# A change to a kernel

A Trainium2 kernel in Tile. Each change is traced through the code before it is run; then its result is given, and at the end why.

## The inputs

The reference program's inputs, by name, type and shape:

~~~text
x: float32 [2708, 128]
adj: float32 [2708, 2708]
L0_gnn_W: float32 [128, 128]
L0_gnn_b: float32 [128]
L1_gnn_Wq: float32 [1024, 128]
L1_gnn_Wk: float32 [1024, 128]
L1_gnn_Wv: float32 [1024, 128]
L1_gnn_Wo: float32 [128, 1024]
L2_gnn_W_n: float32 [128, 128]
L2_gnn_b_n: float32 [128]
L2_gnn_W_c: float32 [128, 128]
L2_gnn_b_c: float32 [128]
L2_gnn_gamma: float32 [128]
L2_gnn_beta: float32 [128]
L3_gnn_weight: float32 [128, 128]
L3_gnn_bias: float32 [128]
L3_gnn_w1: float32 [128, 256]
L3_gnn_b1: float32 [128]
~~~

## The kernel

This version passes the check below. Parts that the changes do not touch are left out, as marked.

~~~python
# ... lines 1 to 4 stand in the diff
from concourse.masks import make_identity
from concourse._compat import with_exitstack
FP = mybir.dt.float32
AF = mybir.ActivationFunctionType
ALU = mybir.AluOpType
AX = mybir.AxisListType
PSUM = bass.MemoryType.PSUM
DRAM = bass.MemoryType.DRAM
P = 128
BK = 512
HEAD = 8
GRP = 4
SLOT = 32
KS = 16
ROOM = (16, 9, 8, 7, 7, 7, 6, 6, 6, 5, 5, 5, 5, 4, 4, 4, 4, 3, 3, 3, 2, 2)
# ... lines 20 to 26 left out
C1, C2, C3, C4, C5 = (
    c * ALPHA**n
    for n, c in enumerate((2.6071958561, 3.3987033779, 2.9538204677, 1.9332496968, 1.0), 1)
# ... lines 30 to 56 left out
):
    nc = tc.nc
    N, C = x.shape
# ... lines 60 to 63 left out
    NG = C // GRP
    rows = _cuts(N, P)
    NT = len(rows)
    NF = N // P
    REM = N - NF * P
# ... lines 69 to 73 left out
    const = ctx.enter_context(tc.tile_pool(name="const", bufs=1))
    keep = ctx.enter_context(tc.tile_pool(name="keep", bufs=1))
    dram = ctx.enter_context(tc.tile_pool(name="dram", bufs=1, space=DRAM))
    ident = const.tile([P, P], FP, name="ident")
    make_identity(nc, ident)
    ones = const.tile([P, P], FP, name="ones")
    nc.gpsimd.memset(ones, 1.0)
# ... lines 81 to 90 left out
    for t, (r0, _) in enumerate(rows):
# ... lines 92 to 96 left out
    list_d = dram.tile([N, REC], I32, name="list_d")
# ... lines 98 to 102 left out
    def neighbours(t, sz, a):
# ... lines 104 to 113 left out
        nc.scalar.activation(
            a[:sz], a[:sz], AF.Relu, scale=-1.0, accum_out=below[:sz, t : t + 1]
        )
        yield
    def load_rows(eng, dst, src):
        if NF:
            eng.dma_start(dst[:, :NF], src[: NF * P].rearrange("(t p) c -> p t c", p=P))
        if REM:
            eng.dma_start(dst[:REM, NF], src[NF * P :])
    def store_rows(eng, dst, src):
        if NF:
            eng.dma_start(dst[: NF * P].rearrange("(t p) c -> p t c", p=P), src[:, :NF])
        if REM:
            eng.dma_start(dst[NF * P :], src[:REM, NF])
    load_rows(nc.sync, x_sb, x)
# ... lines 129 to 151 left out
    def norm_relu(pool, ps, name):
# ... lines 153 to 156 left out
        for t, (_, sz) in enumerate(rows):
# ... lines 158 to 163 left out
        for t, (_, sz) in enumerate(rows):
            nc.vector.tensor_scalar(
                h[:sz, t], x_sb[:sz, t], mv[:sz, t, 0:1], rstd[:sz, t : t + 1],
                ALU.subtract, ALU.mult,
            )
            nc.scalar.activation(h[:sz, t], h[:sz, t], AF.Relu)
        for t0, tw in _cuts(NT, 4):
            pt = ps.tile([P, BK], FP, name="ln_ps", tag="tr")
            s0 = rows[t0][0]
            w = rows[t0 + tw - 1][0] + rows[t0 + tw - 1][1] - s0
            for t in range(tw):
                sz = rows[t0 + t][1]
                nc.tensor.transpose(
                    pt[:, t * P : t * P + sz], h[:sz, t0 + t], ident[:sz, :sz]
                )
            nc.vector.tensor_copy(hT[:, s0 : s0 + w], pt[:, :w])
        return h, hT
    with ExitStack() as ph:
        lp = ph.enter_context(tc.tile_pool(name="l0", bufs=1))
# ... lines 183 to 185 left out
        ps = ph.enter_context(tc.tile_pool(name="l0_ps", bufs=3, space=PSUM))
# ... lines 187 to 196 left out
        def turned(t, a, both):
            sz = rows[t][1]
            at = tp.tile([P, NT, P], FP, name="a_tr")
            for m0, mw in _cuts(NT, 4):
                pt = ps.tile([P, 4, P], FP, name="a_ps", tag="tr")
                whole = sum(rows[m0 + m][1] == P for m in range(mw))
                for m in range(mw):
                    c0, cw = rows[m0 + m]
                    nc.tensor.transpose(pt[:cw, m, :sz], a[:sz, c0 : c0 + cw], ident[:sz, :sz])
                if whole:
                    if both and (m0 // 4) % 2:
                        nc.vector.tensor_copy(at[:, m0 : m0 + whole, :sz], pt[:, :whole, :sz])
                    else:
                        nc.scalar.copy(at[:, m0 : m0 + whole, :sz], pt[:, :whole, :sz])
                if whole < mw:
                    nc.scalar.copy(at[:REM, NF, :sz], pt[:REM, whole, :sz])
# ... lines 213 to 218 left out
        with tc.manual_schedule():
            nat = [rows_of_adj(t) for t in range(2)]
            for t, (_, sz) in enumerate(rows):
# ... lines 222 to 226 left out
            nc.vector.reciprocal(rstd, rstd)
            for t0, tw in _cuts(NT, 4):
                pt = ps.tile([P, BK], FP, name="ln_ps", tag="tr")
                s0 = rows[t0][0]
                w = rows[t0 + tw - 1][0] + rows[t0 + tw - 1][1] - s0
                for t in range(t0, t0 + tw):
                    sz = rows[t][1]
                    h = hp.tile([P, C], FP, name="h_0", bufs=6)
                    nc.vector.tensor_scalar(
                        h[:sz], x_sb[:sz, t], mv[:sz, t, 0:1], rstd[:sz, t : t + 1],
                        ALU.subtract, ALU.mult,
                    )
                    nc.scalar.activation(h[:sz], h[:sz], AF.Relu)
                    o = (t - t0) * P
                    nc.tensor.transpose(pt[:, o : o + sz], h[:sz], ident[:sz, :sz])
                nc.scalar.copy(hT[:, s0 : s0 + w], pt[:, :w])
            for t, (r0, sz) in enumerate(rows):
                pf = pm.tile([P, C], FP, name="fc_ps", tag="mm")
                nc.tensor.matmul(pf[:sz], hT[:, r0 : r0 + sz], w0_sb, start=True, stop=False)
                nc.tensor.matmul(pf[:sz], ones[0:1, :sz], b0_sb, start=False, stop=True)
                nc.scalar.copy(fc[:sz, t], pf[:sz])
# ... lines 248 to 251 left out
            def products(n):
                for _ in range(min(n, len(ready))):
                    t, m = ready.pop(0)
# ... lines 255 to 264 left out
            for t, (r0, sz) in enumerate(rows):
                if t + 2 < NT:
                    nat.append(rows_of_adj(t + 2))
                a = nat[t]
                nc.vector.reduce_sum(deg[:sz, t : t + 1], a[:sz], axis=AX.X)
# ... lines 270 to 272 left out
                nc.vector.reciprocal(d, d)
# ... lines 274 to 281 left out
            for t in range(STAY):
                nc.vector.scalar_tensor_tensor(
                    x_sb[:, t], sums0[t // 4][:, t % 4], dinv[:, t : t + 1], x_sb[:, t],
                    ALU.mult, ALU.add,
                )
            def product(t):
                sz = rows[t][1]
                at = there.pop(t)
                po = pm.tile([P, C], FP, name="l0_o", tag="mm")
                for m, (_, mz) in enumerate(rows):
# ... lines 292 to 294 left out
                nc.vector.scalar_tensor_tensor(
                    x_sb[:sz, t], po[:sz], dinv[:sz, t : t + 1], x_sb[:sz, t],
                    ALU.mult, ALU.add,
                )
            for t in range(STAY, NT):
                if t + 2 < NT:
                    nat.append(rows_of_adj(t + 2))
                there[t] = turned(t, nat[t - STAY], True)
                if t > STAY:
                    product(t - 1)
            product(NT - 1)
    VW = HEAD + 1
    QKV = 3 * HEAD + 1
    q_at, k_at, v_at = (slice(i * HEAD, (i + 1) * HEAD) for i in range(3))
    qkv_c = dram.tile([P, N + 1, QKV], FP, name="qkv_c")
# ... lines 310 to 316 stand in the diff
        if sh + n <= P:
            return [(0, n, sh, r)]
        return [(0, P - sh, sh, r), (P - sh, n, 0, r + 1)]
    def from_heads(eng, dst, src, d, t0, nt, n=P):
        for p0, p1, c, r in runs(d, t0, n):
            eng.dma_start(dst[p0:p1], src[c : c + p1 - p0, r : r + nt])
    def to_heads(eng, dst, src, d, t0, nt, n=P):
        for p0, p1, c, r in runs(d, t0, n):
            eng.dma_start(dst[c : c + p1 - p0, r : r + nt], src[p0:p1])
    top = keep.tile([P, 4], FP, name="top")
    most2 = keep.tile([P, 2, C], FP, name="most2")
    x1_d = dram.tile([N, C], FP, name="x1_d")
    store_rows(nc.sync, x1_d, x_sb)
    with ExitStack() as ph:
        lp = ph.enter_context(tc.tile_pool(name="l1p", bufs=1))
        wk_pool = ph.enter_context(tc.tile_pool(name="l1w", bufs=2))
        op = ph.enter_context(tc.tile_pool(name="l1o", bufs=2))
        ps = ph.enter_context(tc.tile_pool(name="l1p_ps", bufs=2, space=PSUM))
        pm = ph.enter_context(tc.tile_pool(name="l1p_pm", bufs=6, space=PSUM))
        def by_head(src, name):
# ... lines 337 to 339 left out
            for i0, iw in _cuts(KC, 4):
# ... lines 341 to 343 left out
                c0, cw = i0 * P // HEAD, iw * P // HEAD
                nc.vector.tensor_copy(
                    dst[:, :, c0 : c0 + cw],
# ... lines 347 to 349 left out
        wT = [
            by_head(w, f"wT{i}")
            for i, w in enumerate((wq, wk, wv))
        ]
        _, hT = norm_relu(lp, ps, "1")
# ... lines 355 to 357 left out
        for c0, cw in cols:
            ot = op.tile([P, BK, QKV], FP, name="qkv")
            nc.gpsimd.memset(ot[:, :, 3 * HEAD :], 1.0)
            for i in range(3):
                for e in range(HEAD):
                    pq = pm.tile([P, BK], FP, name="qkv_ps", tag="mm")
                    nc.tensor.matmul(
                        pq[:, :cw], wT[i][:, e], hT[:, c0 : c0 + cw], start=True, stop=True
                    )
                    scale = (C**-0.5, 1.0, 1.0)[i]
                    to = ot[:, :cw, i * HEAD + e]
                    if e % 2:
                        nc.scalar.mul(to, pq[:, :cw], scale)
                    else:
                        nc.vector.tensor_scalar_mul(to, pq[:, :cw], scale)
            nc.sync.dma_start(qkv_c[:, c0 : c0 + cw], ot[:, :cw])
    def load_wo(lp, wk_pool, ps, tag):
# ... lines 375 to 377 left out
        woT = lp.tile([P, HEAD, C], FP, name="woT")
        for k0, kw in _cuts(HEAD, 4):
            pt = ps.tile([P, 4, C], FP, name="wo_ps", tag="tr")
            for k in range(kw):
                nc.tensor.transpose(pt[:, k], wo_h[:, k0 + k], ident)
            nc.vector.tensor_copy(woT[:, k0 : k0 + kw], pt[:, :kw])
        return woT
    def project_out(op, ps, woT, t):
        r0, sz = rows[t]
# ... lines 387 to 393 stand in the diff
                nc.tensor.matmul(
                    po[:sz], o[:, :sz, k], woT[:, k], start=k == k0, stop=k == k0 + kw - 1
# ... lines 396 to 402 stand in the diff
        big = ph.enter_context(tc.tile_pool(name="l1_big", bufs=3))
        tm = ph.enter_context(tc.tile_pool(name="l1_tm", bufs=2))
        sm = ph.enter_context(tc.tile_pool(name="l1_sm", bufs=2))
        fp = ph.enter_context(tc.tile_pool(name="l1_f", bufs=2))
        yp = ph.enter_context(tc.tile_pool(name="l1_y", bufs=2))
        ftp = ph.enter_context(tc.tile_pool(name="l1_ft", bufs=8))
        ps_t = ph.enter_context(tc.tile_pool(name="l1_pst", bufs=2, space=PSUM))
        ps_m = ph.enter_context(tc.tile_pool(name="l1_psm", bufs=1, space=PSUM))
        ps_g = ph.enter_context(tc.tile_pool(name="l1_psg", bufs=2, space=PSUM))
        ps_q = ph.enter_context(tc.tile_pool(name="l1_psq", bufs=1, space=PSUM))
        cw = lp.tile([P, NT, KS], FP, name="c_w")
        B_W = 29
        def features(mul, k, b, f, kp=None):
            n, T = k.shape[:2]
            kp = k if kp is None else kp
# ... lines 418 to 422 left out
            nc.scalar.copy(b[:, :, 1:9], k)
            nc.scalar.copy(f[:, :, :8], k)
# ... lines 425 to 430 left out
            for a in range(2):
                mul(
                    crs[:, :, :, 2 * a : 2 * a + 2],
                    kh[:, :, :, 2:4],
                    ks[:, :, :, a : a + 1].to_broadcast([n, T, 2, 2]),
                )
            o = 8
            for h in range(2):
                mul(
                    f[:, :, o : o + 16].rearrange("p t (a b) -> p t a b", a=4),
                    kh[:, :, h, :, None].to_broadcast([n, T, 4, 4]),
                    inn[:, :, h, None, :4].to_broadcast([n, T, 4, 4]),
# ... lines 443 to 445 left out
            for a in range(2):
                mul(
                    three[:, :, :, a],
                    kh[:, :, :, 2 - 2 * a : 4 - 2 * a],
                    inn[:, :, :, 4 + a : 5 + a].to_broadcast([n, T, 2, 2]),
                )
            o += 8
            for src, w in ((inn, 6), (crs, 4)):
                for h in range(2):
                    mul(
                        f[:, :, o : o + 4 * w].rearrange("p t (a b) -> p t a b", a=w),
                        src[:, :, h, :, None].to_broadcast([n, T, w, 4]),
                        kh[:, :, 1 - h, None, :].to_broadcast([n, T, w, 4]),
# ... lines 459 to 461 left out
        def weights():
            W = lp.tile([P, B_ALL], FP, name="W")
            two = sm.tile([P, 1, HEAD], FP, name="w_k")
            nc.vector.tensor_scalar_add(
                two.rearrange("p o (c w) -> p (o c) w", w=2),
                ident[:, :4, None].to_broadcast([P, 4, 2]),
                1.0,
            )
            b = sm.tile([P, 1, B_W], FP, name="w_b")
            f = sm.tile([P, 1, F_ALL], FP, name="w_f")
            nc.vector.memset(b, 1.0)
            features(lambda o, x, y: nc.vector.tensor_tensor(o, x, y, ALU.mult), two, b, f)
            pt = ps_t.tile([P, BK], FP, name="w_t", tag="tr")
            nc.tensor.transpose(pt[:, :4], f[:4, 0], ident[:4, :4])
            y = sm.tile([P, 4], FP, name="w_y")
            nc.vector.tensor_copy(y, pt[:, :4])
            a = sm.tile([P, 4], FP, name="w_a")
            u = sm.tile([P, 4], FP, name="w_u")
            nc.vector.tensor_scalar(a, y, 1.5, None, ALU.is_gt)
            for low in (3.0, 6.0):
                nc.vector.tensor_scalar(u, y, low, None, ALU.is_gt)
                nc.vector.tensor_tensor(a, a, u, ALU.add)
            nc.vector.tensor_tensor(u, a, a, ALU.mult)
            nc.vector.tensor_tensor(u, u, a, ALU.subtract)
            d = sm.tile([P, 1], FP, name="w_d")
            nc.vector.reduce_sum(d, u, axis=AX.X)
            nc.vector.tensor_scalar(u, a, 4.0, 2.0, ALU.mult, ALU.add)
            nc.vector.tensor_tensor(u, u, d.to_broadcast([P, 4]), ALU.add)
            nc.vector.reciprocal(u, u)
            nc.vector.tensor_scalar_mul(u, u, 20.0 * C5)
            for h in range(2):
                o = 9 + 6 * h
                nc.vector.tensor_copy(
                    W[:, o : o + 4].rearrange("p (c w) -> p c w", w=2),
                    u[:, 2 * h : 2 * h + 2, None].to_broadcast([P, 2, 2]),
# ... lines 497 to 500 left out
            r = sm.tile([1, F_ALL], FP, name="w_r")
# ... lines 502 to 510 left out
            pt = ps_t.tile([P, BK], FP, name="w_t", tag="tr")
            nc.tensor.matmul(pt[:, :1], r, ones[0:1, 0:1], start=True, stop=True)
            m = sm.tile([P, 1], FP, name="w_m")
            nc.vector.tensor_copy(m, pt[:, :1])
            nc.vector.tensor_scalar_mul(W, W, m)
            nc.vector.memset(W[:8, 0:1], C1)
            nc.vector.memset(W[:8, 1:9], C2)
            nc.vector.memset(W[:8, 9:], 0.0)
            return W
        def prepare(g, got):
# ... lines 521 to 527 stand in the diff
                nc.gpsimd.tensor_tensor(sq, raw[:, :, :, at], raw[:, :, :, at], ALU.mult)
                yield
                n2 = sm.tile([P, GRP, NT], FP, name="n2")
                nc.vector.reduce_sum(n2, sq, axis=AX.X)
                nc.vector.tensor_reduce(
                    most2[:, e, g * GRP : (g + 1) * GRP], n2, axis=AX.X, op=ALU.max
# ... lines 534 to 550 stand in the diff
            yield
        def sums(g, ro):
            vs = got[g][1]
# ... lines 554 to 564 stand in the diff
                from_heads(nc.sync, raw[:, i], qkv_c, g * GRP + i, 0, NT)
            yield "loaded"
            kv = lp.tile([P, NT, GRP, 2, HEAD], FP, name="n_kv", tag="n_kv")
            qn = lp.tile([P, NT, GRP, HEAD], FP, name="n_q")
            for dst, src in (
                (kv[:, :, :, 0], k_at),
                (kv[:, :, :, 1], v_at),
                (qn, q_at),
            ):
# ... lines 574 to 576 left out
            hs = slice(g * GRP, (g + 1) * GRP)
            store_rows(
                nc.sync,
                kv_n[:, hs].rearrange("n i k -> n (i k)"),
                kv.rearrange("p t i e k -> p t (i e k)"),
            )
            store_rows(
                nc.sync, q_n[:, hs].rearrange("n i k -> n (i k)"), qn.rearrange("p t i k -> p t (i k)")
            )
            yield
        def search(t):
# ... lines 588 to 590 left out
            yield "loaded"
            yield from neighbours(t, sz, a)
        def ahead(gens):
            gens = list(gens)
            next(gens[0])
            yield
            for a, b in zip(gens, gens[1:] + [None]):
                for n, _ in enumerate(a):
                    yield
                    if n == 0 and b is not None:
                        next(b)
                        yield
        def in_order():
            B = KS + 1
            cnt = sm.tile([P, NT], FP, name="s_cnt")
            on = lp.tile([P, NT, KS], FP, name="s_on", tag="r_on")
            nc.vector.tensor_scalar(on, nval, 0.0, None, ALU.is_gt)
            nc.vector.reduce_sum(cnt, on, axis=AX.X)
            ki = tm.tile([P, B, NT], I32, name="s_ki", tag="tmp")
            nc.gpsimd.iota(ki, pattern=[[-1, B], [0, NT]], base=KS, channel_multiplier=0)
            ui = tm.tile([P, P], I32, name="s_ui", tag="c_q")
            nc.gpsimd.iota(ui, pattern=[[1, P]], base=0, channel_multiplier=-1)
            yield
            up = tm.tile([P, P], FP, name="s_up", tag="c_q")
            nc.vector.tensor_copy(up, ui)
            nc.vector.tensor_scalar(up, up, 0.0, None, ALU.is_gt)
            is_in = tm.tile([P, B, NT], FP, name="s_in", tag="tmp")
            nc.vector.tensor_copy(is_in, ki)
            nc.vector.tensor_tensor(
                is_in, is_in, cnt[:, None].to_broadcast([P, B, NT]), ALU.is_equal
# ... lines 621 to 623 left out
            W = B * NT
            pt = ps_t.tile([P, BK], FP, name="s_tot", tag="tr")
            nc.tensor.matmul(pt[:, :W], ones, flat_in, start=True, stop=True)
            acc = [big.tile([P, W], FP, name=f"s_acc{i}", tag="big") for i in range(2)]
            nc.vector.memset(acc[0][:, :1], 0.0)
            nc.vector.tensor_copy(acc[0][:, 1:], pt[:, : W - 1])
            pt = ps_t.tile([P, BK], FP, name="s_pre", tag="tr")
# ... lines 631 to 634 left out
            a, b = acc
            w = 1
            while w < W:
                nc.vector.tensor_copy(b[:, :w], a[:, :w])
                nc.vector.tensor_tensor(b[:, w:], a[:, w:], a[:, : W - w], ALU.add)
# ... lines 640 to 642 left out
            nc.vector.tensor_tensor(a, a, pre, ALU.add)
            nc.vector.tensor_tensor(a, a, flat_in, ALU.mult)
            place = sm.tile([P, NT], FP, name="s_place")
            nc.vector.reduce_sum(
                place, a.rearrange("p (b t) -> p t b", t=NT), axis=AX.X
            )
            at = sm.tile([P, NT], I32, name="s_at")
            nc.vector.tensor_copy(at, place)
            yield
            for t, (_, sz) in enumerate(rows):
                nc.gpsimd.indirect_dma_start(
                    out=list_d,
                    out_offset=bass.IndirectOffsetOnAxis(ap=at[:sz, t : t + 1], axis=0),
# ... lines 656 to 660 left out
            load_rows(nc.sync, srt, list_d)
            for _ in range(4):
# ... lines 663 to 665 left out
            for t, room in enumerate(ROOM):
# ... lines 667 to 669 left out
            nc.vector.tensor_reduce(
                full, over.rearrange("p t k -> p (t k)"), axis=AX.X, op=ALU.max
            )
            yield
        S = 2
        def from_neighbours():
            nc.scalar.activation(cw, s_val, AF.Exp, scale=2.0)
            yield
            yield
            nc.vector.tensor_scalar_add(cw, cw, -1.0)
            todo = [(t, s0, w) for t in range(NT) for s0, w in _cuts(ROOM[t], S)]
            qs, kvs, cs, accs = {}, {}, {}, {}
            done = []
            def load(b):
                t, s0, w = todo[b]
                r0, sz = rows[t]
                if s0 == 0:
                    qs[t] = tm.tile([P, C, HEAD], FP, name="c_q", tag="c_q")
                    nc.gpsimd.indirect_dma_start(
# ... lines 689 to 691 left out
                        in_offset=bass.IndirectOffsetOnAxis(ap=s_row[:sz, t], axis=0),
                    )
                kvs[b] = big.tile([P, S, C, 2, HEAD], FP, name="c_kv", tag="big")
                for e in range(w):
                    nc.gpsimd.indirect_dma_start(
# ... lines 697 to 699 left out
                        in_offset=bass.IndirectOffsetOnAxis(
                            ap=s_nbr[:sz, t, s0 + e : s0 + e + 1], axis=0
                        ),
                    )
            def logits(b):
                t, s0, w = todo[b]
                sz = rows[t][1]
                cs[b] = sm.tile([P, S, C], FP, name="c_c")
                for e in range(w):
                    z = tm.tile([P, C, HEAD], FP, name="c_z", tag="tmp")
                    nc.vector.tensor_tensor(
                        z[:sz], kvs[b][:sz, e, :, 0], qs[t][:sz], ALU.mult
                    )
# ... lines 713 to 753 stand in the diff
                while done:
                    t = done.pop()
                    sz = rows[t][1]
                    nc.gpsimd.indirect_dma_start(
                        out=more_n.rearrange("n c k -> n (c k)"),
                        out_offset=bass.IndirectOffsetOnAxis(ap=s_row[:sz, t], axis=0),
                        in_=accs.pop(t)[:sz].rearrange("p c k -> p (c k)"),
# ... lines 761 to 766 stand in the diff
                    load(b + 1)
                    yield
                if b < len(todo):
                    yield from logits(b)
                store()
# ... lines 772 to 818 stand in the diff
            while gens:
                for gen in list(gens):
                    try:
                        next(gen)
                        yield
                    except StopIteration:
                        gens.remove(gen)
# ... lines 826 to 832 stand in the diff
            while done <= need:
# ... lines 834 to 851 stand in the diff
        bqs = [lp.tile([P, NT, B_W], FP, name=f"bq{i}") for i in range(2)]
        for b in bks + bqs:
            nc.gpsimd.memset(b, 1.0)
        def mul_v(o, x, y):
            nc.vector.tensor_tensor(o, x, y, ALU.mult)
        def mul_g(o, x, y):
            nc.gpsimd.tensor_tensor(o, x, y, ALU.mult)
        got = []
        fks, ys, fqs, fts, pms, mws, ros = {}, {}, {}, {}, {}, {}, {}
        def keys(d, h):
            t0, t1 = parts[h]
            T = t1 - t0
            raw = got[d // GRP][0][:, d % GRP, t0:t1]
# ... lines 865 to 867 left out
            y = ys[d, h] = yp.tile([P, TM, VW, B_ALL], FP, name="y")
            mul_g(
                y[:, :T],
                b[:, :T, None, :B_ALL].to_broadcast([P, T, VW, B_ALL]),
                raw[:, :, 2 * HEAD :, None].to_broadcast([P, T, VW, B_ALL]),
            )
        def queries(d):
# ... lines 875 to 878 left out
            nc.scalar.copy(kp, k)
            features(mul_v, k, bqs[d % 2], fqs[d], kp)
        def moments(d, h, n0, n1):
            if d not in pms:
                pms[d] = ps_m.tile([P, BK], FP, name="m_ps")
            for t in range(*parts[h])[n0:n1]:
                sz, m = rows[t][1], t - parts[h][0]
                nc.tensor.matmul(
                    pms[d][:, : B_ALL * VW],
# ... lines 888 to 892 left out
        def weighted(d):
            mws[d] = sm.tile([P, VW, B_ALL], FP, name="mw")
            nc.vector.tensor_tensor(
                mws[d],
                pms.pop(d)[:, : B_ALL * VW].rearrange("p (k b) -> p k b", k=VW),
                W[:, None].to_broadcast([P, VW, B_ALL]),
                ALU.mult,
            )
        chunks = [(h, a, min(4, b - a)) for h, (b0, b1) in enumerate(parts)
                  for a, b in [(x, b1) for x in range(b0, b1, 4)]]
        NCH = len(chunks)
        def turn(d, c):
            h, t0, n = chunks[c]
            pt = ps_t.tile([P, 4, P], FP, name="f_ps", tag="tr")
            for m in range(n):
                nc.tensor.transpose(pt[:, m], fqs[d][:, t0 + m], ident)
            fts[d, c] = ftp.tile([P, 4, P], FP, name="fT")
            nc.scalar.copy(fts[d, c][:, :n], pt[:, :n])
        def evaluate(d, c):
            h, t0, n = chunks[c]
            g, i = d // GRP, d % GRP
            if g not in ros:
                ros[g] = kp.tile([P, NT, GRP, VW], FP, name="o_raw")
            pg = ps_g.tile([P, 4, BK // 2], FP, name="g_ps")
            ft = fts.pop((d, c))
            for m in range(n):
                nc.tensor.matmul(
                    pg[:, m, : B_ALL * VW],
# ... lines 921 to 925 left out
            z = tm.tile([P, 4, VW, B_ALL], FP, name="z")
            nc.vector.tensor_tensor(
                z[:, :n],
                pg[:, :n, : B_ALL * VW].rearrange("p t (k b) -> p t k b", k=VW),
                bqs[d % 2][:, t0 : t0 + n, None, :B_ALL].to_broadcast([P, n, VW, B_ALL]),
                ALU.mult,
            )
            nc.vector.reduce_sum(
                ros[g][:, t0 : t0 + n, i],
                z[:, :n],
                axis=AX.X,
            )
        with tc.manual_schedule():
# ... lines 939 to 944 stand in the diff
                while len(got) <= d // GRP:
                    run(soon.pop(0))
                keys(d, h)
                if (d % GRP, h) == (0, 0) and d // GRP + 1 < NG:
                    soon.append(prepare(d // GRP + 1, got))
            begin(0, 0)
            begin(0, 1)
            queries(0)
            for c in range(NCH):
# ... lines 954 to 961 left out
            for d in range(D):
                for c in range(NCH):
# ... lines 964 to 966 left out
                    if c == per:
                        begin(d + 2, 0)
                    if d + 1 < D:
                        moments(d + 1, h, at * step_n, (at + 1) * step_n)
                        if c == NCH - 1:
                            weighted(d + 1)
                    evaluate(d, c)
                    if d + 1 < D:
# ... lines 975 to 995 stand in the diff
        g_l = ph.enter_context(tc.tile_pool(name="l1g_l", bufs=1, space=PSUM))
        g_t = ph.enter_context(tc.tile_pool(name="l1g_t", bufs=1, space=PSUM))
        g_o = ph.enter_context(tc.tile_pool(name="l1g_o", bufs=1, space=PSUM))
        q_f = dram.tile([N, P, HEAD], FP, name="q_f")
        k_f = dram.tile([N, P, HEAD], FP, name="k_f")
        v_f = dram.tile([N, P, VW], FP, name="v_f")
        o_f = dram.tile([N, P, HEAD], FP, name="o_f")
        nc.vector.memset(top, 0.0)
        p2 = gp.tile([C, 2], FP, name="p2")
        for e in range(2):
            pt = g_t.tile([P, BK], FP, name="g_tr", tag="tr")
            nc.tensor.transpose(pt[:C, :P], most2[:, e], ident)
            nc.vector.tensor_reduce(p2[:, e : e + 1], pt[:C, :P], axis=AX.X, op=ALU.max)
        nc.vector.tensor_tensor(top[:, 0:1], p2[:, 0:1], p2[:, 1:2], ALU.mult)
        nc.vector.tensor_tensor(top[:, 1:2], p2[:, 0:1], p2[:, 1:2], ALU.max)
        nc.vector.tensor_reduce(top[:, 2:3], nval, axis=AX.XY, op=ALU.max)
        nc.vector.tensor_reduce(top[:, 3:4], nval, axis=AX.XY, op=ALU.min)
        nc.vector.tensor_scalar_mul(top[:, 3:4], top[:, 3:4], -1.0)
        low = gp.tile([P, 1], FP, name="low")
        nc.vector.tensor_reduce(low, below, axis=AX.X, op=ALU.max)
        nc.vector.tensor_tensor(top[:, 3:4], top[:, 3:4], low, ALU.max)
        nc.vector.tensor_tensor(top[:, 3:4], top[:, 3:4], full, ALU.max)
        pt = g_t.tile([P, BK], FP, name="g_tr", tag="tr")
        nc.tensor.transpose(pt[:4, :P], top, ident)
        t4 = gp.tile([4, 1], FP, name="top4")
        nc.vector.tensor_reduce(t4, pt[:4, :P], axis=AX.X, op=ALU.max)
        pt = g_t.tile([P, BK], FP, name="g_tr", tag="tr")
# ... lines 1023 to 1029 left out
        nc.vector.tensor_tensor(bnd[:, 4:5], bnd[:, 4:5], bnd[:, 2:3], ALU.mult)
        nc.vector.tensor_scalar(bnd[:, 1:2], bnd[:, 1:2], MOST**2, None, ALU.is_le)
        nc.vector.tensor_tensor(bnd[:, 4:5], bnd[:, 4:5], bnd[:, 1:2], ALU.mult)
        nc.vector.tensor_scalar(bnd[:, 5:6], bnd[:, 3:4], 0.0, None, ALU.is_le)
        nc.vector.tensor_scalar(ovf, bnd[:, 5:6], -1.0, 1.0, ALU.mult, ALU.add)
        pt = g_t.tile([P, BK], FP, name="g_tr", tag="tr")
        nc.tensor.matmul(pt[:, :1], ones[0:1], bnd[:, 5:6], start=True, stop=True)
        nc.vector.tensor_copy(few, pt[:, :1])
        nc.vector.tensor_tensor(bnd[:, 4:5], bnd[:, 4:5], bnd[:, 5:6], ALU.mult)
        flag = gp.tile([1, 2], I32, name="flag")
        nc.vector.tensor_scalar(flag[:, 0:1], bnd[:, 4:5], -1.0, 1.0, ALU.mult, ALU.add)
        nc.vector.tensor_scalar(
            flag[:, 1:2], bnd[:, 4:5], -float(C), float(C), ALU.mult, ALU.add
# ... lines 1043 to 1053 left out
        def flat(src):
            return src.rearrange("r c h -> (r c) h")
        with tc.For_i(0, heads) as d:
            nat = []
            for src in (q_f, k_f, v_f):
                a = gp.tile([P, NT, src.shape[2]], FP, name=f"g_nat{len(nat)}")
                f = flat(src)[bass.ds(d * N, N)]
                load_rows(nc.sync, a, f)
                nat.append(a)
            q, k, v = nat
            kT = gp.tile([HEAD, N], FP, name="g_kT")
            for t, (r0, sz) in enumerate(rows):
# ... lines 1066 to 1069 left out
            for t, (r0, sz) in enumerate(rows):
# ... lines 1071 to 1077 left out
                for c, (c0, cw) in enumerate(cols):
                    nc.tensor.matmul(
                        pl[:sz, c, :cw], qT[:, :sz], kT[:, c0 : c0 + cw], start=True, stop=True
                    )
                    nc.vector.scalar_tensor_tensor(
                        an[:sz, c0 : c0 + cw],
                        pl[:sz, c, :cw],
                        0.5,
                        an[:sz, c0 : c0 + cw],
                        ALU.mult,
                        ALU.add,
                    )
                mx = gw.tile([P, 1], FP, name="g_mx")
                nc.vector.tensor_reduce(mx[:sz], an[:sz], axis=AX.X, op=ALU.max)
                nc.vector.tensor_scalar_mul(mx[:sz], mx[:sz], -2.0)
                nc.scalar.activation(an[:sz], an[:sz], AF.Exp, bias=mx[:sz], scale=2.0)
                po = g_o.tile([P, VW], FP, name="g_acc")
                for m, (m0, mz) in enumerate(rows):
# ... lines 1096 to 1104 left out
                rs = gw.tile([P, 1], FP, name="g_rs")
                nc.vector.reciprocal(rs[:sz], po[:sz, HEAD:])
                nc.vector.tensor_scalar_mul(o[:sz, t], po[:sz, :HEAD], rs[:sz])
            store_rows(nc.sync, flat(o_f)[bass.ds(d * N, N)], o)
        with tc.For_i(0, once):
            for r0, sz in rows:
                b = gw.tile([P, P, HEAD], FP, name="bounce", tag="b")
                nc.sync.dma_start(b[:, :sz], o_f[r0 : r0 + sz].rearrange("r c h -> c r h"))
                nc.sync.dma_start(o_c[:, r0 : r0 + sz], b[:, :sz])
            load_rows(nc.sync, x_sb, x1_d)
            woT = load_wo(gp, gp, g_t, "wo")
            for t in range(NT):
                for _ in project_out(gw, g_t, woT, t):
                    pass
    with ExitStack() as ph:
        lp = ph.enter_context(tc.tile_pool(name="l2", bufs=1))
        wk_pool = ph.enter_context(tc.tile_pool(name="l2w", bufs=2))
        ap = ph.enter_context(tc.tile_pool(name="l2_adj", bufs=4))
        ps = ph.enter_context(tc.tile_pool(name="l2_ps", bufs=2, space=PSUM))
# ... lines 1124 to 1129 left out
        nc.vector.tensor_tensor(bias, bias, bc_sb, ALU.add)
# ... lines 1131 to 1133 left out
        nc.vector.tensor_tensor(di, di, deg, ALU.add)
        nc.vector.reciprocal(di, di)
        diB = lp.tile([P, N], FP, name="diB")
        for t, (r0, sz) in enumerate(rows):
# ... lines 1138 to 1140 left out
            nc.tensor.matmul(pd[:, :sz], ones[:sz], dg[:sz, :sz], start=True, stop=True)
            nc.scalar.copy(diB[:, r0 : r0 + sz], pd[:, :sz])
        ag = lp.tile([C, N], FP, name="ag")
        with tc.tile_pool(name="l2_pa", bufs=1, space=PSUM) as pa:
# ... lines 1145 to 1159 left out
        for c, (c0, cw) in enumerate(cols):
# ... lines 1161 to 1174 left out
        for c, (c0, cw) in enumerate(cols):
# ... lines 1176 to 1185 left out
    with ExitStack() as ph:
        lp = ph.enter_context(tc.tile_pool(name="l3", bufs=1))
# ... lines 1188 to 1194 left out
        with tc.tile_pool(name="l3w", bufs=1) as wk_pool, tc.tile_pool(
            name="l3_pw", bufs=4, space=PSUM
        ) as ps, tc.tile_pool(name="l3_tab", bufs=4) as tp:
# ... lines 1198 to 1241 left out
        with tc.tile_pool(name="l3_more", bufs=2) as mp, tc.tile_pool(
            name="l3_once", bufs=1
        ) as m1, tc.tile_pool(name="l3_mps", bufs=1, space=PSUM) as ps:
# ... lines 1245 to 1324 left out
        gp = ph.enter_context(tc.tile_pool(name="l3_g", bufs=4))
# ... lines 1326 to 1335 left out
        sm = ph.enter_context(tc.tile_pool(name="l3_sm", bufs=2))
        ps = ph.enter_context(tc.tile_pool(name="l3_ps", bufs=3, space=PSUM))
        pm = ph.enter_context(tc.tile_pool(name="l3_pm", bufs=3, space=PSUM))
        for t, (_, sz) in enumerate(rows):
# ... lines 1340 to 1391 left out
~~~

## The check

Each version is built for the chip and then run in the instruction-level simulator with its race detector on. The run must end, and the outputs must be finite and agree with the reference within bounds. A version can fail by a data race, a semaphore race, a deadlock, NaN or inf, wrong values, a read of memory that it has not written, or a refusal by the build. The simulator fills memory that was never written with NaN and refuses most reads of bytes that still belong to an earlier tile. Tile gives a tile its slot at its first write; tiles of one tag take their slots in the order in which the code first writes them, while other ready work may be reordered; a deadlock over slots is found when the kernel is built.

## Change 1, to the kernel above

~~~diff
--- before.py
+++ after.py
@@ -1,4 +1,5 @@
 from contextlib import ExitStack
+from itertools import chain
 import concourse.bass as bass
 import concourse.tile as tile
 from concourse import mybir
@@ -310,7 +311,7 @@
     o_c = dram.tile([P, N, HEAD], FP, name="o_c")
     q_n = dram.tile([N, C, HEAD], FP, name="q_n")
     kv_n = dram.tile([N, C, 2 * HEAD], FP, name="kv_n")
-    more_n = dram.tile([N, C, VW], FP, name="more_n")
+    more_n = dram.tile([NT * P, C, VW], FP, name="more_n")
     o_g = dram.tile([NG, P, GRP * NT * VW], FP, name="o_g")
     def runs(d, t0, n=P):
         sh, r = d * N % P, d * N // P + t0
@@ -387,7 +388,7 @@
         o = op.tile([P, P, HEAD], FP, name="o_cr", tag="tmp")
         nc.sync.dma_start(o[:, :sz], o_c[:, r0 : r0 + sz])
         for _ in range(AHEAD):
-            yield
+            yield "loaded"
         for k0, kw in _cuts(HEAD, 2):
             po = ps.tile([P, C], FP, name="l1_o", tag="tr")
             for k in range(k0, k0 + kw):
@@ -396,7 +397,8 @@
                 )
             nc.vector.tensor_tensor(x_sb[:sz, t], x_sb[:sz, t], po[:sz], ALU.add)
             yield
-    AHEAD = 8
+    AHEAD = 1
+    WAIT = 3
     with ExitStack() as ph:
         lp = ph.enter_context(tc.tile_pool(name="l1_c", bufs=1))
         kp = ph.enter_context(tc.tile_pool(name="l1_k", bufs=2))
@@ -521,7 +523,7 @@
             raw = kp.tile([P, GRP, NT, QKV], FP, name="raw")
             for i in range(GRP):
                 from_heads(nc.sync, raw[:, i], qkv_c, g * GRP + i, 0, NT)
-            for _ in range(AHEAD):
+            for _ in range(8):
                 yield
             for e, at in enumerate((q_at, k_at)):
                 sq = lp.tile([P, GRP, NT, HEAD], FP, name="sq")
@@ -534,17 +536,11 @@
                 )
                 yield
             v = raw[:, :, :, 2 * HEAD :]
-            part = sm.tile([P, GRP, VW], FP, name="v_part")
-            nc.vector.reduce_sum(
-                part, v[:, :, :NF].rearrange("p i t k -> p i k t"), axis=AX.X
-            )
-            if REM:
-                nc.vector.tensor_tensor(part[:REM], part[:REM], v[:REM, :, NF], ALU.add)
-            yield
             pt = ps_t.tile([P, BK], FP, name="v_t", tag="tr")
-            nc.tensor.matmul(
-                pt[:, : GRP * VW], ones, part.rearrange("p i k -> p (i k)"), start=True, stop=True
-            )
+            for t, (_, sz) in enumerate(rows):
+                nc.tensor.matmul(
+                    pt[:, : GRP * VW], ones[:sz], v[:sz, :, t], start=t == 0, stop=t == NT - 1
+                )
             vs = sm.tile([P, GRP, VW], FP, name="v_sum")
             nc.vector.tensor_copy(vs.rearrange("p i k -> p (i k)"), pt[:, : GRP * VW])
             got.append((raw, vs))
@@ -554,11 +550,7 @@
             nc.gpsimd.tensor_tensor(
                 ro, ro, vs[:, None].to_broadcast([P, NT, GRP, VW]), ALU.add
             )
-            flat = ro.rearrange("p t i k -> p (t i k)")
-            w = NF * GRP * VW
-            nc.sync.dma_start(o_g[g, :, :w], flat[:, :w])
-            if REM:
-                nc.sync.dma_start(o_g[g, :REM, w:], flat[:REM, w:])
+            nc.sync.dma_start(o_g[g], ro.rearrange("p t i k -> p (t i k)"))
         def by_node(g):
             raw = big.tile([P, GRP, NT, QKV], FP, name="n_raw", tag="big")
             for i in range(GRP):
@@ -713,41 +705,37 @@
                     yield
                     nc.vector.reduce_sum(cs[b][:sz, e], z[:sz], axis=AX.X)
                     yield
+            def weigh(b):
+                t, s0, w = todo[b]
+                sz = rows[t][1]
+                c = cs[b]
+                nc.scalar.activation(c[:sz, :w], c[:sz, :w], AF.Exp)
+                for e in range(w):
+                    nc.scalar.activation(
+                        c[:sz, e], c[:sz, e], AF.Copy, scale=cw[:sz, t, s0 + e : s0 + e + 1]
+                    )
             def values(b):
                 t, s0, w = todo[b]
-                r0, sz = rows[t]
+                sz = rows[t][1]
                 c, kv = cs.pop(b), kvs.pop(b)
                 if s0 == 0:
                     accs[t] = lp.tile([P, C, VW], FP, name="c_acc", tag="n_kv")
                 acc = accs[t]
-                nc.vector.tensor_tensor(
-                    c[:sz, :w],
-                    c[:sz, :w],
-                    cw[:sz, t, s0 : s0 + w, None].to_broadcast([sz, w, C]),
-                    ALU.mult,
-                )
                 for e in range(w):
-                    first = s0 + e == 0
-                    z = acc[:, :, :HEAD]
-                    if not first:
-                        z = tm.tile([P, C, HEAD], FP, name="c_z", tag="tmp")
+                    z = acc
+                    if s0 + e:
+                        z = tm.tile([P, C, VW], FP, name="c_v", tag="tmp")
+                    nc.scalar.copy(z[:sz, :, HEAD], c[:sz, e])
                     nc.vector.tensor_tensor(
-                        z[:sz],
+                        z[:sz, :, :HEAD],
                         kv[:sz, e, :, 1],
                         c[:sz, e, :, None].to_broadcast([sz, C, HEAD]),
                         ALU.mult,
                     )
                     yield
-                    if first:
-                        nc.vector.tensor_copy(acc[:sz, :, HEAD], c[:sz, e])
-                        continue
-                    nc.vector.tensor_tensor(
-                        acc[:sz, :, :HEAD], acc[:sz, :, :HEAD], z[:sz], ALU.add
-                    )
-                    nc.vector.tensor_tensor(
-                        acc[:sz, :, HEAD], acc[:sz, :, HEAD], c[:sz, e], ALU.add
-                    )
-                    yield
+                    if s0 + e:
+                        nc.vector.tensor_tensor(acc[:sz], acc[:sz], z[:sz], ALU.add)
+                        yield
                 if s0 + w == ROOM[t]:
                     done.append(t)
             def store():
@@ -761,6 +749,12 @@
                         in_offset=None,
                     )
             load(0)
+            if REM:
+                none = tm.tile([P, C * VW], FP, name="none", tag="tmp")
+                nc.gpsimd.memset(none, 0.0)
+                nc.sync.dma_start(
+                    more_n[N:].rearrange("n c k -> n (c k)"), none[: NT * P - N]
+                )
             yield
             for b in range(len(todo) + 1):
                 if b + 1 < len(todo):
@@ -772,47 +766,35 @@
                 if b:
                     yield from values(b - 1)
                 if b < len(todo):
-                    t, _, w = todo[b]
-                    sz = rows[t][1]
-                    nc.scalar.activation(cs[b][:sz, :w], cs[b][:sz, :w], AF.Exp)
+                    weigh(b)
             store()
             yield
             yield
         def normalise(g):
-            w = GRP * VW
             ro = tm.tile([P, NT, GRP, VW], FP, name="r_raw", tag="tmp")
             co = tm.tile([P, NT, GRP, VW], FP, name="r_more", tag="c_q")
-            flat = ro.rearrange("p t i k -> p (t i k)")
-            nc.sync.dma_start(flat[:, : NF * w], o_g[g, :, : NF * w])
-            if REM:
-                nc.sync.dma_start(flat[:REM, NF * w :], o_g[g, :REM, NF * w :])
-            hs = slice(g * GRP, (g + 1) * GRP)
-            load_rows(
-                nc.sync,
+            nc.sync.dma_start(ro.rearrange("p t i k -> p (t i k)"), o_g[g])
+            nc.sync.dma_start(
                 co.rearrange("p t i k -> p t (i k)"),
-                more_n[:, hs].rearrange("n i k -> n (i k)"),
+                more_n[:, g * GRP : (g + 1) * GRP].rearrange("(t p) i k -> p t (i k)", p=P),
             )
             for _ in range(AHEAD):
-                yield
+                yield "loaded"
             rs = sm.tile([P, NT, GRP], FP, name="r_rs")
             on = lp.tile([P, GRP, NT, HEAD], FP, name="r_on")
+            nc.vector.tensor_tensor(ro, ro, co, ALU.add)
+            yield
+            nc.vector.reciprocal(rs, ro[:, :, :, HEAD])
+            nc.vector.tensor_tensor(
+                on.rearrange("p i t k -> p t i k"),
+                ro[:, :, :, :HEAD],
+                rs[:, :, :, None].to_broadcast([P, NT, GRP, HEAD]),
+                ALU.mult,
+            )
             for t0, nt, sz in ((0, NF, P), (NF, 1, REM)):
-                if not (nt and sz):
-                    continue
-                ts = slice(t0, t0 + nt)
-                nc.vector.tensor_tensor(ro[:sz, ts], ro[:sz, ts], co[:sz, ts], ALU.add)
-                yield
-                nc.vector.reciprocal(rs[:sz, ts], ro[:sz, ts, :, HEAD])
-                yield
-                nc.vector.tensor_tensor(
-                    on[:sz, :, ts].rearrange("p i t k -> p t i k"),
-                    ro[:sz, ts, :, :HEAD],
-                    rs[:sz, ts, :, None].to_broadcast([sz, nt, GRP, HEAD]),
-                    ALU.mult,
-                )
-                for i in range(GRP):
-                    to_heads(nc.sync, o_c, on[:sz, i, ts], g * GRP + i, t0, nt, sz)
-                yield
+                for i in range(GRP if sz else 0):
+                    to_heads(nc.sync, o_c, on[:sz, i, t0 : t0 + nt], g * GRP + i, t0, nt, sz)
+            yield
         woT = load_wo(lp, big, ps_t, "big")
         def by_turns(a, b):
             gens = [a, b]
@@ -826,7 +808,8 @@
         first = by_turns(
             ahead(search(t) for t in range(NT)), ahead(by_node(g) for g in range(NG))
         )
-        beside = [(in_order(), -1), (from_neighbours(), -1)]
+        first = chain(first, in_order(), from_neighbours())
+        beside = []
         done = 0
         for t, (r0, sz) in enumerate(rows):
             need = min((((r0 + sz) * P - 1) // N) // GRP, NG - 1)
@@ -834,18 +817,23 @@
                 beside.append((normalise(done), done))
                 done += 1
             beside.append((project_out(tm, ps_t, woT, t), need))
-        def step(gens, summed):
-            while gens and gens[0][1] < summed:
-                try:
-                    next(gens[0][0])
+        under_way = []
+        def step(n, summed):
+            if len(under_way) < 2 and beside and beside[0][1] < summed:
+                under_way.append([beside.pop(0)[0], n + WAIT])
+                next(under_way[-1][0])
+                return True
+            while under_way and under_way[0][1] <= n:
+                if next(under_way[0][0], "done") != "done":
                     return True
-                except StopIteration:
-                    gens.pop(0)
+                under_way.pop(0)
+            return False
         def run(gen):
             for _ in gen:
                 pass
         mid = NT // 2
         parts = [(0, mid), (mid, NT)]
+        PACE = 2
         TM = max(b - a for a, b in parts)
         W = weights()
         bks = [lp.tile([P, TM, B_W], FP, name=f"bk{i}") for i in range(2)]
@@ -939,6 +927,7 @@
             D = NG * GRP
             run(prepare(0, got))
             soon = []
+            n, owed = 0, 0
             def begin(d, h):
                 if d >= D:
                     return
@@ -975,21 +964,26 @@
                         turn(d + 1, c)
                     if soon and next(soon[0], "done") == "done":
                         soon.pop(0)
-                    for _ in range(2):
-                        if first is not None:
-                            try:
-                                next(first)
-                            except StopIteration:
-                                first = None
-                        else:
-                            step(beside, max(d // GRP - 1, 0))
+                    n += 1
+                    owed += PACE
+                    while owed >= 1 and first is not None:
+                        owed -= 1
+                        cnt=globals().setdefault("CNT",[0]); cnt[0]+=1
+                        if next(first, "done") == "done":
+                            print("PIECES", cnt, n)
+                            first = None
+                    if first is None:
+                        owed = 0
+                        for _ in range(3):
+                            step(n, max(d // GRP - 1, 0))
                 g = d // GRP
                 if d % GRP == GRP - 1:
                     sums(g, ros.pop(g))
                 if d + 2 < D:
                     queries(d + 2)
-            while step(beside, NG):
-                pass
+            while beside or under_way:
+                if not step(n, NG):
+                    n += 1
     with ExitStack() as ph:
         gp = ph.enter_context(tc.tile_pool(name="l1g", bufs=1))
         gw = ph.enter_context(tc.tile_pool(name="l1g_w", bufs=2))
~~~

### Trace

1. The hunks, in order.
   - Import of `chain`.
   - `more_n` grows from `[N, C, VW]` to `[NT * P, C, VW]` in DRAM.
   - `project_out` yields `"loaded"` after its `o_c` load. `AHEAD` goes from 8 to 1, and `WAIT = 3` is new.
   - `prepare` waits a fixed 8 pieces. The value sum moves from a Vector reduce plus one matmul to NT accumulating matmuls in a `w_t`-style PSUM tile, tag `tr`.
   - `sums` stores all of `ro` to `o_g[g]`.
   - `weigh` puts Exp and the `cw` scale on ScalarE. `values` uses one `[P, C, VW]` product tile, tag `tmp`.
   - `none` zeroes the tail of `more_n`.
   - `normalise` works on all partitions at once and yields `"loaded"`.
   - `first` becomes a chain with `in_order` and `from_neighbours`, so `beside` holds only `normalise` and `project_out`.
   - `step` keeps two generators in `under_way`. The main loop counts `n` and `owed`, prints a piece count, and the final flush changes.

2. Sizes. `ROOM` has 22 entries, one per tile, so NT is 22 and N lies in 2689..2816. The shapes `top` and `p2` fit C = 128, giving NG = 32 and D = 128. N itself is printed with the inputs: `x` is [2708, 128]. N = 2708 (NF = 21, REM = 20) is used for worked numbers, and the finding is tested over the whole range in step 9.

3. Value sum in `prepare`. Are the operands legal? `ones[:sz]` is [sz, 128], and `v[:sz, :, t]` is [sz, 4, 9], 36 moving columns. The output is 36 fp32 columns, inside one 2 KiB bank. `start=t == 0` is the first matmul's clear, and the others add, as the Trainium skill's PSUM page requires of a group. No other group is written into that tile between them. The last trip uses sz = 20, so the stray rows of tile 21 are kept out. This closes.

4. Whole-tile `o_g[g]`. Are partitions 20..127 of tile 21 of `ro` written? `raw[:, i]` is loaded by `from_heads(..., 0, NT)` with n = P, so all partitions hold data. `turn` transposes `fqs[d][:, t0 + m]` whole, and `reduce_sum` writes `ros[g][:, t0 : t0 + n, i]` on all partitions. The matmul's middle lines are left out, but its result is read on all partitions by the same full-width `z`. The store and the later load have the same 792-column shape. Bytes match.

5. `more_n` tail. `none[: NT * P - N]` is 108 rows of 1152 values, stored to `more_n[N:]`; the memset precedes it. The scatter through `s_row` covers nodes 0..N-1. `normalise` reads `(t p)` with 22 * 128 rows, all named by one write or the other. The sum on stray rows has a zero added to it, so `more_n` brings nothing undefined there.

6. `values` and `weigh`. For s0 + e = 0, `z = acc`: ScalarE writes column HEAD and Vector writes columns 0..7, so all nine are written before any add. For later e, `c_v` gets the same two writes before `acc + z`. `weigh(b)` follows `logits(b)` in trip b, and `values(b)` follows in trip b + 1, so the exponent is written first. `scale=cw[...]` is a [sz, 1] pointer operand, which ScalarE takes. The `cw` row is shifted by -1 before the loop, as before. The `tmp` slot grows from 4096 to 4608 bytes only if it was the largest; `r_raw` at 22 * 36 * 4 = 3168 is smaller, but `o_cr` is 128 * 8 * 4 = 4096, and `z` in `evaluate` has another tag. The growth is about 1 KiB over two slots at most, and the total cannot be formed.

7. Does `first` end before `beside` starts? `step` runs only where `first is None` inside the loop. The main loop gives 2 pieces for each n. Parts of 11 tiles give chunks 4, 4, 3, so NCH = 6 and n reaches 768, or 1536 pieces. `from_neighbours` needs about 242 for logits, 220 for values and 65 loads. Part of `neighbours` is left out, so the total stays open, but room of roughly 1000 pieces remains for 22 searches and 32 groups. The flush no longer drains `first`, which would matter only past 1536.

8. The new `step`. May `project_out(t)` start while a `normalise` it depends on is unfinished? The list is built by `while done <= need`, then `beside.append((project_out(...), need))`. For t = 0, `need = (16383 // 2708) // 4` = 6 // 4 = 1. So the list begins norm0 (0), norm1 (1), proj0 (1). The start test is only `len(under_way) < 2 and beside[0][1] < summed`. `summed` says that `sums` has stored `o_g`; it says nothing of `normalise`.

   Run it from n0, with summed at least 2.
   - n0, call 1: norm0 starts, due n0 + 3. Call 2: norm1 starts, due n0 + 3. Call 3: not due, False.
   - n0 + 1 and n0 + 2: two are under way and neither is due, so nothing is issued.
   - n0 + 3, call 1: norm0 issues its add and yields. Call 2: norm0 issues reciprocal, product and `to_heads`, and yields. Call 3: norm0 is done and popped; the while goes on to norm1, which issues its add and yields True.
   - n0 + 4, call 1: one is under way and `beside[0]` is proj0 with 1 < summed. proj0 starts, and `next(under_way[-1][0])` issues `nc.sync.dma_start(o[:, :sz], o_c[:, r0 : r0 + sz])`.
   - n0 + 4, call 2: only now does norm1 issue its `to_heads` into `o_c`.

9. Are those bytes truly norm1's? `runs` puts head d at flat position d * N, row d * N // P. Rows 0..127 of `o_c` are flat 0..16383, and heads 4, 5 and 6 begin at 10832, 13540 and 16248. They belong to group 1, so rows from about 84 up are not yet written when proj0 loads them. For any N in 2689..2816, 16383 // N is 5 or 6, so need is 1 each time. If summed were only 1 at the start, norm1 would wait, but proj0 carries the same threshold; once norm1 starts, proj0 takes the second place at the next call. The old `step` ran `gens[0][0]` to its end before the next generator, and that ordering is what was removed. The earlier yields of `AHEAD` come after the load, so they do not help.

10. Can Tile mend this? It derives dependencies from the order in which the code issues accesses. The load comes before the store, so it would make the store wait for the load. The access is ordered, hence no race, and no cycle arises. The only printed stores into `o_c` before this are norm0's. The later `bounce` store is in the fallback.

11. The rest. The flush raises n when `step` is False, so it ends, and the same overtaking occurs there if `first` finishes late. The `print` only counts pieces and does not alter instructions.

12. Weighing. Step 8 holds on every schedule, because it is fixed by generator order. proj0 is forecast to read `o_c` bytes that nothing has written. The fill is NaN, which would otherwise travel through `woT` matmuls into `x_sb`, so a report as NaN is the near alternative. Space and the length of `first` are lesser risks. The expected first failure is a read of unwritten DRAM.

Verdict before the run: it reads memory that it has not written, or goes out of bounds (chance of passing: 4 in 100).

### Result

The version produced NaN or inf.

~~~text
NonfiniteError: o_c_1895 has 44416 nan elements, 33.88671875%
~~~

## Trying a fix

Steps 8 and 9 found this: `project_out(0)` loads 128 * 128 * 8 = 131072 values of `o_c` before group 1's `to_heads`. With N = 2708, positions 10832 to 16383 are unwritten: 5552 * 8 = 44416, the reported 33.88671875%. Its start needs a test on stored groups.

~~~diff
--- before.py
+++ after.py
@@ -795,4 +795,5 @@
                 for i in range(GRP if sz else 0):
                     to_heads(nc.sync, o_c, on[:sz, i, t0 : t0 + nt], g * GRP + i, t0, nt, sz)
+            settled.append(g)
             yield
         woT = load_wo(lp, big, ps_t, "big")
@@ -815,10 +816,16 @@
             need = min((((r0 + sz) * P - 1) // N) // GRP, NG - 1)
             while done <= need:
-                beside.append((normalise(done), done))
+                beside.append((normalise(done), done, 0))
                 done += 1
-            beside.append((project_out(tm, ps_t, woT, t), need))
+            beside.append((project_out(tm, ps_t, woT, t), need, need + 1))
         under_way = []
+        settled = []
         def step(n, summed):
-            if len(under_way) < 2 and beside and beside[0][1] < summed:
+            if (
+                len(under_way) < 2
+                and beside
+                and beside[0][1] < summed
+                and beside[0][2] <= len(settled)
+            ):
                 under_way.append([beside.pop(0)[0], n + WAIT])
                 next(under_way[-1][0])
~~~

Groups settle in list order, so `need + 1` of them cover every row that a projection loads, and its load is now issued after their stores. A refused start falls through to the `normalise` under way, so the flush still ends. At most two generators hold `tmp` slots, as before. No tile is added. What remains is a second fault hidden behind this one, such as a value on stray partitions or a missed bound. Chance of passing: 88 in 100.

The patched version passed the check.

The run confirms that the count of stored groups removes the NaN; the patched version was not run on a chip. The patch cures the fault: each projection's load is now issued after the stores it needs. It gives up the overlap of a projection's load with a `normalise` it depends on. A refused projection at the head of `beside` also holds back later `normalise` generators. The two-generator `under_way` stays.

## Why change 1 failed

Tile takes dependencies from the order in which the code issues accesses, so a load issued before its producer's store is not made to follow it. The threshold `beside[0][1] < summed` shows only that `sums` has run. Before the change `step` ran `gens[0][0]` to its end, which kept the order. A chip would be harmed too: the load fetches whatever `o_c` holds and adds its projection to `x_sb`.

The trace in hindsight. The cause was right, and step 8 decided it. Step 12 ranked the symptoms the wrong way round: "The expected first failure is a read of unwritten DRAM". The check reported NaN, and in `o_c` itself, before anything could "travel through `woT` matmuls".

Step 7 is false in "The flush no longer drains `first`": the old `while step(beside, NG)` never drained `first`; it drained what was left in `beside`, which then held `in_order` and `from_neighbours` at its head. Its counts 242, 220, 65 and 1536 hold.

The result agrees with N = 2708, step 2's worked value. Step 7's total rested on left-out lines.

To carry over. When a change lets generators that ran one after another overlap, check that each consumer's load is issued after every store that writes the bytes it reads. It is not enough that the producer has started or that the producer's inputs are ready.
